# A change to a kernel

A Trainium2 kernel in raw Bass. Each change is traced through the code before it is run; then its result is given, and at the end why.

## The inputs

From the reference program:

~~~python
kernel_name = 'mk_macaron_d2_jaxref_r8_d0eea1'
~~~

The reference program's inputs, by name, type and shape:

~~~text
L0_attn_hidden_states: float32 [16, 512, 128]
L0_attn_Wq: float32 [128, 128]
L0_attn_bq: float32 [128]
L0_attn_Wk: float32 [128, 128]
L0_attn_bk: float32 [128]
L0_attn_Wv: float32 [128, 128]
L0_attn_bv: float32 [128]
L0_attn_Wo: float32 [128, 128]
L0_attn_bo: float32 [128]
L0_attn_ln_w: float32 [128]
L0_attn_ln_b: float32 [128]
L0_ffn_W: float32 [128, 128]
L0_ffn_b: float32 [128]
L0_ffn_V_r: float32 [128, 32]
L0_ffn_C: float32 [128, 32]
L1_attn_Wq: float32 [128, 128]
L1_attn_bq: float32 [128]
L1_attn_Wk: float32 [128, 128]
L1_attn_bk: float32 [128]
L1_attn_Wv: float32 [128, 128]
L1_attn_bv: float32 [128]
L1_attn_Wo: float32 [128, 128]
L1_attn_bo: float32 [128]
L1_attn_src_blocks: int32 [3]
L1_attn_tgt_blocks: int32 [3]
L1_ffn_gate_w: float32 [8, 128]
L1_ffn_w1: float32 [8, 128, 128]
L1_ffn_w2: float32 [8, 128, 128]
L1_ffn_w3: float32 [8, 128, 128]
L1_ffn_w1s: float32 [1, 128, 128]
L1_ffn_w2s: float32 [1, 128, 128]
L1_ffn_w3s: float32 [1, 128, 128]
~~~

## The kernel

This version passes the check below. Parts that the changes do not touch are left out, as marked.

~~~python
from contextlib import ExitStack
import numpy as np
import concourse.bass as bass
from concourse import mybir
F32 = mybir.dt.float32
F32R = mybir.dt.float32r
I32 = mybir.dt.int32
U32 = mybir.dt.uint32
ALU = mybir.AluOpType
ACT = mybir.ActivationFunctionType
AX_X = mybir.AxisListType.X
P = 128
NB = 16
S = 512
TC = S // P
NH = 16
HD = P // NH
NG = 4
ROWS = 32
NE = 8
EX = NE + 1
HALF = S // 2
MASK_BLOCK = 64
NJ = S // MASK_BLOCK
TOKENS_OF_BLOCK = MASK_BLOCK // NH
EPS = 1e-5
RSQRT_GUESS = float(0x5F3759DF)
ADD0 = 3 * HD
VW = HD + 1
NX = 5
QUADS = 3
B_ST = 0
B_SM = 2
B_UT = 4
B_SIDE, SIDES = 5, 3
WIN = 8
TURN = 12 * WIN
SM_AT = (0, 1, 2, 3, 5, 6, 8, 9)
JOB = 10
UNIT = 1.75
S1_AT = (0, 8, 24, 40)
S2_AT = (48, 64, 80, 88)
S2_MAX_AT = (31, 42, 63, 73)
L1_AT = (16, 32, 56, 72)
L1_MAX_AT = (0, 10, 21, 52)
SIDE_EVENTS = frozenset("ffn_xt ffn_y p0_xt p0_qkv p0_op turn state rows o_t o_y m_xt m_logits m_gt m_gu m_down "
                        "p1_xt p1_qkv p1_op".split())
HOP = 0.8
LAG = {
    "act": {n: HOP for n in "st ffn_xt p0_xt p1_xt o_t m_xt p0_op p1_op state m_gt m_gu".split()},
    "dve": {**{n: HOP for n in "sm ffn_y p0_qkv p1_qkv turn rows o_y m_logits m_down m_probs".split()},
            "m_gu": 2 * HOP},
    "pool": {**{n: HOP for n in "ffn_stats p0_stats p1_stats m_stats p0_sums p0_hi p1_hi m_index".split()},
             "turn": 2 * HOP},
    "sp": {"m_gt": 2 * HOP, "p1_values": HOP},
    "pe": {},
}
class Timeline:
    def __init__(self):
        self.marks = []
    def at(self, pos, name, *args):
        self.marks.append((pos, len(self.marks), name, args))
    def close(self):
        self.no, self.use, count, numbered = {}, {}, {}, []
        ends, uses, moved = [-1e9] * SIDES, [0] * SIDES, {}
        marks = sorted(self.marks, key=lambda m: m[:2], reverse=True)
        def put_back(mark):
            at = len(marks)
            while at and marks[at - 1][:2] < mark[:2]:
                at -= 1
            marks.insert(at, mark)
        while marks:
            pos, i, name, args = marks.pop()
            key = (name,) + args
            if name in SIDE_EVENTS:
                half = moved.get(key[:-1]) if name == "m_down" and args[-1] else None
                if half is not None:
                    bank, first = half
                    if pos < first + 0.7:
                        put_back((first + 0.7, i, name, args))
                        continue
                else:
                    bank = min(range(SIDES), key=lambda k: ends[k])
                    if pos < ends[bank] + 0.15:
                        put_back((ends[bank] + 0.15, i, name, args))
                        continue
                    self.use[key] = bank, uses[bank]
                    uses[bank] += 1
                    if name == "m_down":
                        moved[key[:-1]] = bank, pos
                ends[bank] = pos + (1e6 if name == "m_down" and half is None else 0) + \
                    max(LAG[e].get(name, 0) for e in ("act", "dve"))
            n = count[name] = count.get(name, -1) + 1
            self.no[key] = n
            numbered.append((pos, i, name, args, n))
        self.order = {e: sorted(numbered, key=lambda m: (m[0] + lag.get(m[2], 0), m[1])) for e, lag in LAG.items()}
        return self
def window(t, start, kind, b, g):
    for i in range(WIN):
        t.at(start + i, "st", kind, b, g, i)
    for kc in range(TC):
        t.at(start + 2 * kc + 3.3, "pv", kind, b, g, kc)
    t.at(start + 10.2, "uts", kind, b, g)
    t.at(start + 11.2, "turn", kind, b, g)
    if kind == "S1":
        t.at(start + 14.2, "state", b, g)
def max_job(t, start, kind, b, g):
    seen = [0, 0]
    for slot in SM_AT:
        half = (start + slot + 1) % 2
        t.at(start + slot + 0.01, "sm", kind, b, g, half, seen[half])
        seen[half] += 1
    t.at(start + JOB + 0.6, "mx", kind, b, g)
    t.at(start + JOB + 1.2, "rows", kind, b, g)
def ffn_events(t, start, b, k):
    t.at(start, "ffn_stats", b, k)
    t.at(start + 1.4, "ffn_xt", b, k)
    t.at(start + 2.4, "ffn_bias", b, k)
    t.at(start + 4.2, "ffn_y", b, k)
def moe_events(t, start, units, b, k):
    t.at(start, "m_stats", b, k)
    t.at(start + 1.4, "m_xt", b, k)
    t.at(start + 3.8, "m_logits", b, k)
    t.at(start + 5.2, "m_probs", b, k)
    t.at(start + 7, "m_index", b, k)
    t.at(start + 9.2, "m_gt", b, k)
    for e in range(EX):
        t.at(units + 2 * UNIT * e - 2, "m_xe", b, k, e)
        for h in range(2):
            t.at(units + UNIT * (2 * e + h) + 0.5, "m_gu", b, k, e, h)
    for tc in range(TC):
        for part in range(2):
            t.at(units + 2 * UNIT * EX + 1.4 + 2 * tc + part, "m_down", b, k, tc, part)
def moe_length():
    return 2 * UNIT * EX + 10
def timeline():
    t = Timeline()
    for b in range(NB):
        t0 = b * TURN
        t.at(t0 - 60, "load", b)
        ffn_events(t, t0 - 37, b, 0)
        p = t0 - 30.5
        t.at(p, "p0_stats", b)
        t.at(p + 1.4, "p0_xt", b)
        t.at(p + 4, "p0_res", b)
        for tc in range(TC):
            t.at(p + 4.6 + tc, "p0_qkv", b, tc)
        t.at(p + 9.4, "p0_squares", b)
        t.at(p + 11.5, "p0_sums", b)
        for i in range(2):
            t.at(p + 17 + i, "p0_hi", b, i)
        for g, at in enumerate((-11, -9, -5, 2)):
            for i in range(2):
                t.at(t0 + at + i + 0.4, "p0_op", b, g, i)
        for g in range(NG):
            window(t, t0 + S1_AT[g], "S1", b, g)
            window(t, t0 + S2_AT[g], "S2", b, g)
            max_job(t, t0 + S2_MAX_AT[g], "S2", b, g)
            window(t, t0 + 2 * TURN + L1_AT[g], "L1", b, g)
            max_job(t, t0 + 2 * TURN + L1_MAX_AT[g], "L1", b, g)
        o = t0 + TURN + 5
        t.at(o + 0.4, "o_t", b, 0)
        t.at(o + 1.9, "o_y", b, 0)
        ffn_events(t, o + 3.2, b, 1)
        moe_events(t, o + 8.5, t0 + TURN + 30, b, 0)
        p = t0 + TURN + 72
        t.at(p, "p1_stats", b)
        t.at(p + 1.4, "p1_xt", b)
        t.at(p + 2.4, "p1_res", b)
        for tc in range(TC):
            t.at(p + 4.2 + tc, "p1_qkv", b, tc)
        t.at(p + 8, "p1_values", b)
        for i in range(2):
            t.at(p + 8.2 + i, "p1_hi", b, i)
            for n in range(TC):
                t.at(p + 11.4 + 4 * i + n, "p1_op", b, n, i)
        o = t0 + 2 * TURN + 85
        t.at(o + 0.4, "o_t", b, 1)
        t.at(o + 1.9, "o_y", b, 1)
        if b < NB - 2:
            units = t0 + 3 * TURN + 72
            moe_events(t, t0 + 3 * TURN + 54, units, b, 1)
        else:
            units = o + (17 if b == NB - 1 else 27)
            moe_events(t, o + 3.2, units, b, 1)
        t.at(units + moe_length(), "store", b)
    return t.close()
def signals(nc, ctx, names):
    return {n: ctx.enter_context(nc.semaphore(n)) for n in names.split()}
def build(nc, x, ffn_wT, ffn_vT, ffn_cT, ffn_b, wqkv0, bqkv0, wo0, bo0, lnw, lnb,
          wqkv1, bqkv1, wo1, bo1, src, tgt, gateT, w13, w2, ident, consts, out):
    line = timeline()
    order, no, use = line.order, line.no, line.use
    with ExitStack() as ctx:
        def sb(name, shape, dt=F32):
            return ctx.enter_context(nc.sbuf_tensor(name, shape, dt))
        ps = ctx.enter_context(nc.psum_tensor("ps", [P, 8, 512], F32))
        gates_dram = [nc.dram_tensor(f"gates_dram{i}", [EX * S], F32).ap() for i in range(2)]
        id_sb = sb("id_sb", [P, P])
        con = sb("con", [P, 25])
        weff = sb("weff", [P, P])
        wqkv = [sb(f"wqkv_{i}", [P, 3 * P]) for i in range(2)]
        bqkv = [sb(f"bqkv_{i}", [P, 3 * P]) for i in range(2)]
        wo = [sb(f"wo_{i}", [P, P]) for i in range(2)]
        bo = [sb(f"bo_{i}", [P, P]) for i in range(2)]
        bffn = sb("bffn", [P, P])
        gate_w = sb("gate_w", [P, NE])
        w13_sb = sb("w13_sb", [P, EX, 2, P])
        w2_sb = sb("w2_sb", [P, EX, P])
        maskb = sb("maskb", [P, NJ])
        X = [sb(f"X{i}", [P, TC, P]) for i in range(NX)]
        xT_a = sb("xT_a", [P, S])
        xT_b = sb("xT_b", [P, S])
        xT_m = [sb(f"xT_m{i}", [P, S]) for i in range(2)]
        O = [sb(f"O{i}", [P, TC, P]) for i in range(2)]
        OT = xT_b
        stack0 = [sb(f"stack0{n}", [P, TC * NH, ROWS]) for n in "kq"]
        stack1 = [sb(f"stack1{n}", [P, NH * TC, ROWS]) for n in "kq"]
        qstack = sb("qstack", [P, TC * NG, ROWS])
        kT = [sb(f"kT{i}", [P, NG * S], F32R) for i in range(2)]
        qT = [sb(f"qT{i}", [P, NG * S], F32R) for i in range(2)]
        v_sb = [[sb(f"v{a}_{i}", [P, TC * NH * VW + ROWS - VW]) for i in range(2)] for a in range(2)]
        v_tok = sb("v_tok", [P, NH, TC, VW])
        qk = [sb(f"qk{i}", [P, TC, 2 * P]) for i in range(2)]
        probs = sb("probs", [P, QUADS, NG, S])
# ... lines 226 to 236 left out
        G = sb("G", [P, EX * S])
        gT = sb("gT", [EX, S])
        xe = [sb(f"xe{i}", [P, S]) for i in range(2)]
        th = [sb(f"th{i}", [P, HALF]) for i in range(2)]
        hid = sb("hid", [P, EX, S])
        lg = sb("lg", [P, TC, NE])
        lmax = sb("lmax", [P, TC])
# ... lines 244 to 248 left out
        pick = [sb(f"pick{i}", [P, TC, NE]) for i in range(2)]
        gate = sb("gate", [P, TC, EX])
        loaded = ctx.enter_context(nc.semaphore("loaded"))
        zeroed = ctx.enter_context(nc.semaphore("zeroed"))
        prep = ctx.enter_context(nc.semaphore("prep"))
        weff_psum = ctx.enter_context(nc.semaphore("weff_psum"))
        folded = ctx.enter_context(nc.semaphore("folded"))
# ... lines 256 to 262 left out
        hit = pr[:, 0:3, :]
        w13_flat = w13_sb[:].rearrange("p e k d -> p (e k d)")
        loads = [
            (id_sb[:], ident), (con[:], consts), (weff[:], ffn_wT), (vT, ffn_vT), (cT, ffn_cT),
            (wqkv[0][:], wqkv0), (wqkv[1][:], wqkv1), (wo[0][:], wo0), (wo[1][:], wo1),
            (lnw_sb, lnw), (lnb_sb, lnb), (gate_w[:], gateT), (w13_flat, w13), (w2_sb[:], w2),
# ... lines 269 to 273 left out
        with nc.Block() as setup:
            @setup.sync
            def _(sp):
                for dst, source in loads:
                    sp.dma_start(dst, source).then_inc(loaded, 16)
                sp.wait_ge(loaded, 16 * len(loads))
            @setup.gpsimd
            def _(pool):
                zero = [stack0[0][:], stack0[1][:], qstack[:], mx[:], v_tok[:],
                        v_sb[0][0][:], v_sb[0][1][:], v_sb[1][0][:], v_sb[1][1][:]]
                for t in zero:
                    nc.gpsimd.memset(t, 0.0).then_inc(zeroed, 1)
                pool.wait_ge(zeroed, len(zero))
                ones = [stack0[0][:, :, ADD0:ADD0 + 1], v_tok[:, :, :, HD:HD + 1]]
                ones += [v[:, 0:TC * NH * VW].rearrange("p (x e) -> p x e", e=VW)[:, :, HD:HD + 1] for v in v_sb[0]]
                for t in ones:
                    nc.gpsimd.memset(t, 1.0).then_inc(zeroed, 1)
            @setup.tensor
            def _(pe):
                pe.wait_ge(loaded, 16 * len(loads))
                nc.tensor.matmul(ps[:, 0, 0:P], vT, cT, start=True, stop=True).then_inc(weff_psum, 1)
                pe.wait_ge(prep, 5)
                nc.tensor.matmul(ps[:, 1, 0:P], cmat, weff[:], start=True, stop=True)
                nc.tensor.matmul(ps[:, 1, P:P + NE], cmat, gate_w[:], start=True, stop=True)
                nc.tensor.matmul(ps[:, 1, HALF:S], cmat, w13_flat[:, 4 * S:4 * S + HALF], start=True, stop=True)
                nc.tensor.matmul(ps[:, 2, 0:3 * P], cmat, scaled, start=True, stop=True)
                nc.tensor.matmul(ps[:, 3, 0:3 * P], lnb_sb.to_broadcast([P, P]), wqkv[0][:], start=True, stop=True)
                nc.tensor.matmul(ps[:, 0, 0:3 * P], cmat, wqkv[1][:], start=True, stop=True)
                for i in range(4):
                    ins = nc.tensor.matmul(ps[:, 4 + i, :], cmat, w13_flat[:, i * S:(i + 1) * S], start=True, stop=True)
                ins.then_inc(folded, 1)
            @setup.vector
            def _(dve):
                n = [0]
                def link(ins):
                    n[0] += 1
                    ins.then_inc(prep, 1)
                    dve.wait_ge(prep, n[0])
                scale = float(HD) ** -0.5
                dve.wait_ge(loaded, 16 * len(loads))
                link(nc.vector.tensor_scalar(cmat, id_sb[:], -1.0 / P, None, ALU.add))
                link(nc.vector.tensor_scalar(scaled, wqkv[0][:], lnw_sb, None, ALU.mult))
                link(nc.vector.tensor_scalar(wqkv[1][:, 0:P], wqkv[1][:, 0:P], scale, None, ALU.mult))
# ... lines 317 to 323 left out
                for r in range(3):
# ... lines 325 to 328 left out
                    link(nc.vector.tensor_scalar(hit[:, r, :], hit[:, r, :], pairs_f[:, 0, r:r + 1], None, ALU.mult))
                    link(nc.vector.tensor_tensor(maskb[:], con[:, 0:NJ] if r == 0 else maskb[:], hit[:, r, :],
                                                 ALU.max))
                link(nc.vector.tensor_scalar(maskb[:], maskb[:], -1.0, 1e9, ALU.add, ALU.mult))
                for tile, row in zip(stack1, (con[:, NJ:2 * NJ], maskb[:])):
# ... lines 334 to 341 left out
                for i in range(4):
                    link(nc.vector.tensor_copy(w13_flat[:, i * S:(i + 1) * S], ps[:, 4 + i, :]))
                link(nc.vector.tensor_copy(w13_flat[:, 4 * S:4 * S + HALF], ps[:, 1, HALF:S]))
        x_loaded = [ctx.enter_context(nc.semaphore(f"x_loaded{i}")) for i in range(2)]
        stored = [ctx.enter_context(nc.semaphore(f"stored{i}")) for i in range(2)]
        side_full = [ctx.enter_context(nc.semaphore(f"side_full{i}")) for i in range(SIDES)]
        side_read = [ctx.enter_context(nc.semaphore(f"side_read{i}")) for i in range(SIDES)]
        gates_in = [ctx.enter_context(nc.semaphore(f"gates_in{i}")) for i in range(3)]
        sem = signals(nc, ctx, "dve_step pool_step "
# ... lines 351 to 354 left out
                               "p1_var p1_r p1_res p1_hi p1_lo v_moved "
                               "m_var m_r m_shifted m_exped m_indexed m_gated gates_out m_xe m_tanh")
        o_part = (sem["o0_part"], sem["o1_part"])
        x_dram = x.rearrange("b (c p) d -> b p c d", p=P)
        out_dram = out.rearrange("b (c p) d -> b p c d", p=P)
        def side_bank(key):
            return ps[:, B_SIDE + use[key][0], :]
        def filled(key):
            return side_full[use[key][0]], use[key][1] + 1
        def read(key):
            return side_read[use[key][0]], use[key][1] + 1
        def full_signal(key):
            return side_full[use[key][0]]
        def read_signal(key):
            return side_read[use[key][0]]
        def tok(b):
            return X[b % NX]
        def window_no(kind, b, g):
            return no[("uts", kind, b, g)]
        def job_no(kind, b, g):
            return no[("mx", kind, b, g)]
        def run_no(b, k):
            return no[("m_stats", b, k)]
        def layer(kind):
            return 1 if kind == "L1" else 0
        def values_of(kind, b):
            return v_sb[layer(kind)][b % 2]
        def x_ready(b, k):
            if k == 0:
                return x_loaded[b % 2], 16 * (b // 2 + 1)
            return sem["o_added"], no[("o_y", b, 0)] + 1
        def moe_x_ready(b, k):
            if k == 0:
                return sem["ffn_done"], no[("ffn_y", b, 1)] + 1
            return sem["o_added"], no[("o_y", b, 1)] + 1
        gu_of = {no[key]: key for key in use if key[0] == "m_gu"}
        def play(engine, steps):
            for _, _, name, args, n in order[engine]:
                if name in steps:
                    steps[name](n, *args)
        block = ctx.enter_context(nc.Block())
        @block.sync
        def _(sp):
            def load(n, b):
                if b >= NX:
                    sp.wait_ge(stored[(b - NX) % 2], 16 * ((b - NX) // 2 + 1))
                sp.dma_start(tok(b)[:], x_dram[b]).then_inc(x_loaded[b % 2], 16)
            def m_gt(n, b, k):
                sp.wait_ge(*read(("m_gt", b, k)))
                sp.dma_start(gates_dram[n % 2].rearrange("(e s) -> e s", e=EX), gT[:]).then_inc(sem["gates_out"], 16)
                sp.wait_ge(sem["gates_out"], 16 * (n + 1))
                if n:
                    sp.wait_ge(sem["m_xe"], EX * n)
                for c in range(3):
                    cols = slice(c * 3 * S, (c + 1) * 3 * S)
                    sp.dma_start(G[:, cols], gates_dram[n % 2][cols].partition_broadcast(P)).then_inc(gates_in[c], 16)
            def p1_values(n, b):
                sp.wait_ge(*read(("p1_qkv", b, TC - 1)))
                v = v_sb[1][b % 2][:, 0:TC * NH * VW].rearrange("p (k g x) -> p k g x", k=TC, g=NG)
                source = v_tok[:].rearrange("p (k q) c e -> p k q (c e)", q=NG)
                for g in range(NG):
                    for q in range(NG):
                        sp.dma_start(v[ROWS * q:ROWS * (q + 1), :, g, :],
                                     source[ROWS * g:ROWS * (g + 1), :, q, :]).then_inc(sem["v_moved"], 16)
            def store(n, b):
                sp.wait_ge(*read(("m_down", b, 1, TC - 1, 0)))
                sp.dma_start(out_dram[b], tok(b)[:]).then_inc(stored[b % 2], 16)
            play("sp", dict(load=load, m_gt=m_gt, p1_values=p1_values, store=store))
            for i in range(2):
                sp.wait_ge(stored[i], 16 * (NB // 2))
        @block.tensor
        def _(pe):
            def take_side(key):
                if use[key][1]:
                    pe.wait_ge(side_read[use[key][0]], use[key][1])
                return side_bank(key)
            def turn_chunks(key, blocks):
                bank = take_side(key)
                for i, t in enumerate(blocks):
                    ins = nc.tensor.transpose(bank[:, i * P:(i + 1) * P], t, id_sb[:])
                ins.then_inc(full_signal(key), 1)
            def project(key, xT, weight, width):
                bank = take_side(key)
                for tc in range(TC):
                    ins = nc.tensor.matmul(bank[:, tc * width:(tc + 1) * width], xT[:, tc * P:(tc + 1) * P], weight,
                                           start=True, stop=True)
                ins.then_inc(full_signal(key), 1)
            def token_chunks(b):
                return [tok(b)[:, tc, :] for tc in range(TC)]
            def ffn_xt(n, b, k):
                pe.wait_ge(*x_ready(b, k))
                turn_chunks(("ffn_xt", b, k), token_chunks(b))
            def ffn_y(n, b, k):
                pe.wait_ge(*read(("ffn_xt", b, k)))
                project(("ffn_y", b, k), xT_a, weff[:], P)
            def p0_xt(n, b):
                pe.wait_ge(sem["ffn_done"], no[("ffn_y", b, 0)] + 1)
                turn_chunks(("p0_xt", b), token_chunks(b))
            def p1_xt(n, b):
                pe.wait_ge(*read(("m_down", b, 0, TC - 1, 0)))
                turn_chunks(("p1_xt", b), token_chunks(b))
            def qkv(key, xT, a, tc):
                bank = take_side(key)
                nc.tensor.matmul(bank[:, 0:3 * P], xT[:, tc * P:(tc + 1) * P], wqkv[a][:],
                                 start=True, stop=True).then_inc(full_signal(key), 1)
            def p0_qkv(n, b, tc):
                pe.wait_ge(*read(("p0_xt", b)))
                qkv(("p0_qkv", b, tc), xT_a, 0, tc)
            def p1_qkv(n, b, tc):
                pe.wait_ge(*read(("p1_xt", b)))
                qkv(("p1_qkv", b, tc), xT_b, 1, tc)
            def p0_op(n, b, g, i):
                pe.wait_ge(sem["p0_lo"], 2 * b + i + 1)
                turn_chunks(("p0_op", b, g, i),
                            [stack0[i][:, tc * NH + NG * g:tc * NH + NG * (g + 1), :] for tc in range(TC)])
            def p1_op(n, b, c, i):
                pe.wait_ge(sem["p1_lo"], 2 * b + i + 1)
                turn_chunks(("p1_op", b, c, i), [stack1[i][:, TC * h:TC * (h + 1), :] for h in range(NG * c, NG * c + NG)])
            def st(n, kind, b, g, i):
                a = layer(kind)
                if i == 0 and kind == "S1":
                    pe.wait_ge(*read(("p0_op", b, g, 1)))
                elif i == 0:
                    pe.wait_ge(sem["rows_added"], job_no(kind, b, g) + 1)
                if n:
                    pe.wait_ge(sem["exp_done"], n)
                for h in range(2):
                    j, kc = 2 * (i % 2) + h, i // 2
                    rows = slice(ROWS * j, ROWS * (j + 1))
                    nc.tensor.matmul(ps[:, B_ST + h, :],
                                     kT[a][rows, g * S + kc * P:g * S + (kc + 1) * P], qT[a][rows, g * S:(g + 1) * S],
                                     start=True, stop=True).then_inc(sem["st_ready"], 1)
            def pv(n, kind, b, g, kc):
                w = window_no(kind, b, g)
                v = values_of(kind, b)
                if kc == 0:
                    if kind == "S1":
                        pe.wait_ge(*read(("p0_qkv", b, TC - 1)))
                    if kind == "L1":
                        pe.wait_ge(sem["v_moved"], 16 * 16 * (b + 1))
                    if w:
                        pe.wait_ge(sem["ut_copied"], w)
                pe.wait_ge(sem["exp_done"], 2 * (n + 1))
                for j in range(NG):
                    at = (kc * NH + NG * g + j) * VW
                    ins = nc.tensor.matmul(ps[ROWS * j:ROWS * (j + 1), B_UT, :], v[:, at:at + ROWS],
                                           probs[:, n % QUADS, j, :], start=(kc == 0), stop=(kc == TC - 1))
                ins.then_inc(sem["pv_done"], 1)
            def turn(n, kind, b, g):
                pe.wait_ge(sem["ut_copied"], n + 1)
                turn_chunks(("turn", kind, b, g), [uts[:, tc * P:(tc + 1) * P] for tc in range(TC)])
            def state(n, b, g):
                pe.wait_ge(sem["state_lo"], n + 1)
                turn_chunks(("state", b, g), [qstack[:, NG * tc:NG * (tc + 1), :] for tc in range(TC)])
            def sm(n, kind, b, g, half, tc):
                a = layer(kind)
                if n % (2 * TC) == 0 and a == 0:
                    pe.wait_ge(*read(("state", b, g)))
                elif n % (2 * TC) == 0:
                    pe.wait_ge(*read(("p1_op", b, TC - 1, 0)))
                    pe.wait_ge(*read(("p1_op", b, TC - 1, 1)))
                if n:
                    pe.wait_ge(sem["sm_read"], n)
                for h in range(2):
                    j = 2 * half + h
                    rows = slice(ROWS * j, ROWS * (j + 1))
                    nc.tensor.matmul(ps[:, B_SM + h, :], qT[a][rows, g * S + tc * P:g * S + (tc + 1) * P],
                                     kT[a][rows, g * S:(g + 1) * S], start=True, stop=True).then_inc(sem["sm_ready"], 1)
            def rows(n, kind, b, g):
                pe.wait_ge(sem["mx_ready"], n + 1)
                turn_chunks(("rows", kind, b, g), [mx[:, NG * tc:NG * (tc + 1), :] for tc in range(TC)])
            def o_t(n, b, a):
                pe.wait_ge(o_part[a], NG * (b + 1))
                turn_chunks(("o_t", b, a), [O[a][:, tc, :] for tc in range(TC)])
            def o_y(n, b, a):
                pe.wait_ge(*read(("o_t", b, a)))
                project(("o_y", b, a), OT, wo[a][:], P)
            def m_xt(n, b, k):
                pe.wait_ge(*moe_x_ready(b, k))
                turn_chunks(("m_xt", b, k), token_chunks(b))
            def m_logits(n, b, k):
                pe.wait_ge(*read(("m_xt", b, k)))
                project(("m_logits", b, k), xT_m[n % 2], gate_w[:], NE)
            def m_gt(n, b, k):
                pe.wait_ge(sem["m_gated"], n + 1)
                bank = take_side(("m_gt", b, k))
                for tc in range(TC):
                    ins = nc.tensor.transpose(bank[0:EX, tc * P:(tc + 1) * P], gate[:, tc, :], id_sb[:])
                ins.then_inc(full_signal(("m_gt", b, k)), 1)
            def m_gu(n, b, k, e, h):
                run, key = run_no(b, k), ("m_gu", b, k, e, h)
                if h == 0:
                    pe.wait_ge(sem["m_xe"], EX * run + e + 1)
                bank = take_side(key)
                source = xe[(EX * run + e) % 2][:, HALF * h:HALF * (h + 1)]
                for i in range(2):
                    ins = nc.tensor.matmul(bank[:, HALF * i:HALF * (i + 1)], w13_sb[:, e, i, :], source,
                                           start=True, stop=True)
                ins.then_inc(full_signal(key), 1)
            def m_down(n, b, k, tc, part):
                key = ("m_down", b, k, tc, 0)
                if part == 0:
                    pe.wait_ge(*read(("m_gu", b, k, NE, tc // 2)))
                    take_side(key)
                for e in ((0, 1, 2, 3, 4), (5, 6, 7, 8))[part]:
                    ins = nc.tensor.matmul(side_bank(key)[:, 0:P], hid[:, e, tc * P:(tc + 1) * P], w2_sb[:, e, :],
                                           start=(e == 0), stop=(e == EX - 1))
                if part == 1:
                    ins.then_inc(full_signal(key), 1)
            play("pe", dict(ffn_xt=ffn_xt, ffn_y=ffn_y, p0_xt=p0_xt, p0_qkv=p0_qkv, p0_op=p0_op, st=st, pv=pv, turn=turn,
                      state=state, sm=sm, rows=rows, o_t=o_t, o_y=o_y, m_xt=m_xt, m_logits=m_logits, m_gt=m_gt,
                      m_gu=m_gu, m_down=m_down, p1_xt=p1_xt, p1_qkv=p1_qkv, p1_op=p1_op))
        @block.scalar
        def _(act):
            def copy_out(key, dst):
                act.wait_ge(*filled(key))
                nc.scalar.activation(dst, side_bank(key), ACT.Copy).then_inc(read_signal(key), 1)
            def ffn_xt(n, b, k):
                copy_out(("ffn_xt", b, k), xT_a[:])
            def p0_xt(n, b):
                copy_out(("p0_xt", b), xT_a[:])
            def p1_xt(n, b):
                copy_out(("p1_xt", b), xT_b[:])
            def o_t(n, b, a):
                copy_out(("o_t", b, a), OT[:])
            def m_xt(n, b, k):
                if n >= 2:
                    act.wait_ge(sem["m_xe"], EX * (n - 1))
                copy_out(("m_xt", b, k), xT_m[n % 2][:])
            def p0_op(n, b, g, i):
                copy_out(("p0_op", b, g, i), (kT, qT)[i][0][:, g * S:(g + 1) * S])
            def p1_op(n, b, c, i):
                key = ("p1_op", b, c, i)
                dst = (kT, qT)[i][1][:].rearrange("p (g c t) -> p c g t", g=NG, c=NH)[:, NG * c:NG * (c + 1), :, :]
                act.wait_ge(*filled(key))
                nc.scalar.activation(dst, side_bank(key).rearrange("p (c g t) -> p c g t", c=NG, g=NG),
                                     ACT.Copy).then_inc(read_signal(key), 1)
            def st(n, kind, b, g, i):
                quad = n // 2
                if n % 2 == 0 and quad >= QUADS:
                    act.wait_ge(sem["pv_done"], quad - QUADS + 1)
                j = 2 * (n % 2)
                act.wait_ge(sem["st_ready"], 2 * (n + 1))
                nc.scalar.activation(probs[:, quad % QUADS, j:j + 2, :], ps[:, B_ST:B_ST + 2, :],
                                     ACT.Exp).then_inc(sem["exp_done"], 1)
            def uts_copy(n, kind, b, g):
                act.wait_ge(sem["pv_done"], TC * (n + 1))
                dst, source = uts[:], ps[:, B_UT, :]
                if kind == "L1":
                    dst = dst.rearrange("p (t c) -> p c t", c=NH)
                    source = source.rearrange("p (c t) -> p c t", c=NH)
                nc.scalar.activation(dst, source, ACT.Copy).then_inc(sem["ut_copied"], 1)
            def state(n, b, g):
                copy_out(("state", b, g), qT[0][:, g * S:(g + 1) * S])
            def m_probs(n, b, k):
                act.wait_ge(sem["m_shifted"], n + 1)
                nc.scalar.activation(el[:], el[:], ACT.Exp).then_inc(sem["m_exped"], 1)
            def m_gt(n, b, k):
                key = ("m_gt", b, k)
                act.wait_ge(*filled(key))
                if n:
                    act.wait_ge(sem["gates_out"], 16 * n)
                nc.scalar.activation(gT[:], side_bank(key)[0:EX, :], ACT.Copy).then_inc(read_signal(key), 1)
            def m_gu(n, b, k, e, h):
                key = ("m_gu", b, k, e, h)
                act.wait_ge(*filled(key))
                if n >= 2:
                    act.wait_ge(*read(gu_of[n - 2]))
                nc.scalar.activation(th[n % 2][:], side_bank(key)[:, 0:HALF], ACT.Tanh,
                                     scale=0.5).then_inc(sem["m_tanh"], 1)
            play("act", dict(ffn_xt=ffn_xt, p0_xt=p0_xt, p1_xt=p1_xt, o_t=o_t, m_xt=m_xt, p0_op=p0_op, p1_op=p1_op, st=st,
                      uts=uts_copy, state=state, m_probs=m_probs, m_gt=m_gt, m_gu=m_gu))
        @block.vector
        def _(dve):
            steps = [0]
            def link(ins):
                steps[0] += 1
                ins.then_inc(sem["dve_step"], 1)
                dve.wait_ge(sem["dve_step"], steps[0])
            def guess(y, v):
                return nc.vector.tensor_scalar(y.bitcast(I32), v.bitcast(I32), -0.5, RSQRT_GUESS, ALU.mult, ALU.add)
            def moments(b, mv):
                for tc in range(TC):
                    ins = nc.vector.bn_stats(stats[:, tc, :], tok(b)[:, tc, :])
                link(ins)
                for tc in range(TC):
                    ins = nc.vector.bn_aggr(mv[:, tc, :], stats[:, tc, :])
                link(ins)
            def norm_input(b, mv, nt, signal):
                moments(b, mv)
                link(nc.vector.tensor_scalar(nt[:, 0, :], mv[:, :, 1], EPS, None, ALU.add))
                guess(nt[:, 1, :], nt[:, 0, :]).then_inc(signal, 1)
            def ffn_stats(n, b, k):
                dve.wait_ge(*x_ready(b, k))
                norm_input(b, f_mv, f_n, sem["ffn_var"])
            def ffn_y(n, b, k):
                key = ("ffn_y", b, k)
                dve.wait_ge(sem["ffn_r"], n + 1)
                dve.wait_ge(sem["ffn_biased"], n + 1)
                dve.wait_ge(*filled(key))
                for tc in range(TC):
# ... lines 656 to 658 left out
                    if tc < TC - 1:
                        continue
                    ins.then_inc(read_signal(key), 1)
                dve.wait_ge(*read(key))
                dve.sem_inc(sem["ffn_done"], 1)
            def p0_stats(n, b):
                dve.wait_ge(sem["ffn_done"], no[("ffn_y", b, 0)] + 1)
                moments(b, p0_mv)
                nc.vector.tensor_scalar(p0_n[:, 0, 0:TC], p0_mv[:, :, 1], EPS, None, ALU.add)
                link(nc.vector.tensor_scalar(p0_n[:, 0, TC:2 * TC], p0_mv[:, :, 1], 1.0 + EPS, EPS * EPS,
                                             ALU.mult, ALU.add))
                guess(p0_n[:, 1, :], p0_n[:, 0, :]).then_inc(sem["p0_var"], 1)
            def qkv(key, a, tc, r, v_dst):
                dve.wait_ge(*filled(key))
                bank = side_bank(key)
                nc.vector.scalar_tensor_tensor(out=qk[a][:, tc, :], in0=bank[:, 0:2 * P], scalar=r,
                                               in1=bqkv[a][:, 0:2 * P], op0=ALU.mult, op1=ALU.add)
                nc.vector.scalar_tensor_tensor(out=v_dst, in0=bank[:, 2 * P:3 * P].rearrange("p (h d) -> p h d", d=HD),
                                               scalar=r, in1=bqkv[a][:, 2 * P:3 * P].rearrange("p (h d) -> p h d", d=HD),
                                               op0=ALU.mult, op1=ALU.add).then_inc(read_signal(key), 1)
            def p0_qkv(n, b, tc):
                if tc == 0:
                    dve.wait_ge(sem["p0_r"], b + 1)
                v = v_sb[0][b % 2][:, 0:TC * NH * VW].rearrange("p (k h e) -> p k h e", k=TC, h=NH)
                qkv(("p0_qkv", b, tc), 0, tc, p0_n[:, 1, TC + tc:TC + tc + 1], v[:, tc, :, 0:HD])
            def p0_sums(n, b):
                dve.wait_ge(sem["p0_squared"], b + 1)
                link(nc.vector.tensor_reduce(norm[:, 0, :].rearrange("p (x w) -> p x w", w=2),
                                             stack0[0][:, :, 0:2 * HD].rearrange("p x (w d) -> p x w d", d=HD),
                                             AX_X, ALU.add))
                link(nc.vector.tensor_scalar(norm[:, 0, :], norm[:, 0, :], 1e-24, None, ALU.max))
                guess(norm[:, 1, :], norm[:, 0, :]).then_inc(sem["p0_summed"], 1)
            def heads0(i):
                return stack0[i][:].rearrange("p (c h) e -> p c h e", c=TC)
            def heads1(i):
                return stack1[i][:].rearrange("p (h c) e -> p c h e", c=TC)
            def source_of(a, i):
                off = P if i == 0 else 0
                return qk[a][:, :, off:off + P].rearrange("p c (h d) -> p c h d", d=HD)
            def p0_hi(n, b, i):
                dve.wait_ge(sem["p0_unit"], b + 1)
                nc.vector.tensor_copy(heads0(i)[:, :, :, 0:HD].bitcast(F32R), source_of(0, i)).then_inc(sem["p0_hi"], 1)
            def p1_stats(n, b):
                dve.wait_ge(*read(("m_down", b, 0, TC - 1, 0)))
                norm_input(b, p1_mv, p1_n, sem["p1_var"])
            def p1_qkv(n, b, tc):
                if tc == 0:
                    dve.wait_ge(sem["p1_r"], b + 1)
                    if b:
                        dve.wait_ge(sem["v_moved"], 16 * 16 * b)
                qkv(("p1_qkv", b, tc), 1, tc, p1_n[:, 1, tc:tc + 1], v_tok[:, :, tc, 0:HD])
            def p1_hi(n, b, i):
                if i == 0:
                    dve.wait_ge(*read(("p1_qkv", b, TC - 1)))
                nc.vector.tensor_copy(heads1(i)[:, :, :, 0:HD].bitcast(F32R), source_of(1, i)).then_inc(sem["p1_hi"], 1)
            def turn(n, kind, b, g):
                key = ("turn", kind, b, g)
                bank = side_bank(key).rearrange("p (x e) -> p x e", e=ROWS)
                dve.wait_ge(*filled(key))
                link(nc.vector.reciprocal(rden[:], bank[:, :, HD]))
                inv = rden[:].unsqueeze(2).to_broadcast([P, TC * NG, HD])
                if kind == "S1":
                    nc.vector.tensor_tensor(st8[:], bank[:, :, 0:HD], inv, ALU.mult).then_inc(read_signal(key), 1)
                    dve.wait_ge(*read(key))
                    nc.vector.tensor_copy(qstack[:, :, 0:HD].bitcast(F32R), st8[:]).then_inc(sem["state_hi"], 1)
                    return
                a = layer(kind)
                heads = O[a][:].rearrange("p c (h d) -> p c h d", d=HD)
                heads = heads[:, :, NG * g:NG * g + NG, :] if a == 0 else heads[:, :, g:NH:NG, :]
                nc.vector.tensor_tensor(heads, bank[:, :, 0:HD].rearrange("p (c j) d -> p c j d", c=TC),
                                        inv.rearrange("p (c j) d -> p c j d", c=TC),
                                        ALU.mult).then_inc(read_signal(key), 1)
                dve.wait_ge(*read(key))
                dve.sem_inc(o_part[a], 1)
            def sm(n, kind, b, g, half, tc):
                dve.wait_ge(sem["sm_ready"], 2 * (n + 1))
                nc.vector.tensor_reduce(negmax[job_no(kind, b, g) % 2][:, tc, 2 * half:2 * half + 2],
                                        ps[:, B_SM:B_SM + 2, :], AX_X, ALU.max, negate=True).then_inc(sem["sm_read"], 1)
            def mx_fill(n, kind, b, g):
                dve.wait_ge(sem["sm_read"], 2 * TC * (n + 1))
                nc.vector.tensor_copy(mx[:, :, ADD0:ROWS],
                                      negmax[n % 2][:].rearrange("p c j -> p (c j)").unsqueeze(2)
                                      .to_broadcast([P, TC * NG, ROWS - ADD0])).then_inc(sem["mx_ready"], 1)
            def rows(n, kind, b, g):
                key = ("rows", kind, b, g)
                target = qT[layer(kind)][:, g * S:(g + 1) * S]
                dve.wait_ge(*filled(key))
                nc.vector.tensor_tensor(target, side_bank(key), target.bitcast(F32), ALU.add).then_inc(read_signal(key), 1)
                dve.wait_ge(*read(key))
                dve.sem_inc(sem["rows_added"], 1)
            def o_y(n, b, a):
                key = ("o_y", b, a)
                dve.wait_ge(sem[("p0_res", "p1_res")[a]], b + 1)
                dve.wait_ge(*filled(key))
                flat = tok(b)[:].rearrange("p c d -> p (c d)")
                nc.vector.tensor_tensor(flat, side_bank(key), flat, ALU.add).then_inc(read_signal(key), 1)
                dve.wait_ge(*read(key))
                dve.sem_inc(sem["o_added"], 1)
            def m_stats(n, b, k):
                dve.wait_ge(*moe_x_ready(b, k))
                norm_input(b, m_mv, m_n, sem["m_var"])
            def m_logits(n, b, k):
                key = ("m_logits", b, k)
                dve.wait_ge(sem["m_r"], n + 1)
                dve.wait_ge(*filled(key))
                r = m_n[:, 1, :].unsqueeze(2).to_broadcast([P, TC, NE])
                nc.vector.tensor_tensor(lg[:], side_bank(key)[:, 0:TC * NE].rearrange("p (c e) -> p c e", e=NE), r,
                                        ALU.mult).then_inc(read_signal(key), 1)
                dve.wait_ge(*read(key))
                link(nc.vector.tensor_reduce(lmax[:], lg[:], AX_X, ALU.max))
                nc.vector.tensor_tensor(el[:], lg[:], lmax[:].unsqueeze(2).to_broadcast([P, TC, NE]),
                                        ALU.subtract).then_inc(sem["m_shifted"], 1)
            def m_probs(n, b, k):
                dve.wait_ge(sem["m_exped"], n + 1)
                link(nc.vector.tensor_reduce(lmax[:], el[:], AX_X, ALU.add))
                link(nc.vector.reciprocal(lmax[:], lmax[:]))
                link(nc.vector.tensor_tensor(pr[:], el[:], lmax[:].unsqueeze(2).to_broadcast([P, TC, NE]), ALU.mult))
            def m_index(n, b, k):
# ... lines 777 to 787 left out
                ins.then_inc(sem["m_indexed"], 1)
            def m_gu(n, b, k, e, h):
                key = ("m_gu", b, k, e, h)
                dve.wait_ge(sem["m_tanh"], n + 1)
                link(nc.vector.scalar_tensor_tensor(out=th[n % 2][:], in0=th[n % 2][:], scalar=1.0,
                                                    in1=side_bank(key)[:, 0:HALF], op0=ALU.add, op1=ALU.mult))
                nc.vector.tensor_tensor(hid[:, e, HALF * h:HALF * (h + 1)], side_bank(key)[:, HALF:S], th[n % 2][:],
                                        ALU.mult).then_inc(read_signal(key), 1)
            def m_down(n, b, k, tc, part):
                if part == 0:
                    return
                key = ("m_down", b, k, tc, 0)
                dve.wait_ge(*filled(key))
                nc.vector.tensor_tensor(tok(b)[:, tc, :], side_bank(key)[:, 0:P], tok(b)[:, tc, :],
                                        ALU.add).then_inc(read_signal(key), 1)
# ... lines 803 to 806 left out
        def _(pool):
            steps = [0]
            def link(ins):
                steps[0] += 1
                ins.then_inc(sem["pool_step"], 1)
                pool.wait_ge(sem["pool_step"], steps[0])
            def newton(nt):
                v, y, t = nt[:, 0, :], nt[:, 1, :], nt[:, 2, :]
                for i in range(3):
                    link(nc.gpsimd.tensor_tensor(t, y, y, ALU.mult))
                    link(nc.gpsimd.tensor_tensor(t, t, v, ALU.mult))
                    link(nc.gpsimd.tensor_scalar(t, t, -0.5, 1.5, ALU.mult, ALU.add))
                    ins = nc.gpsimd.tensor_tensor(y, y, t, ALU.mult)
                    if i < 2:
                        link(ins)
                return ins
            def wide(tile):
                return tile[:].unsqueeze(1).to_broadcast([P, TC, P])
            def per_token(tile):
                return tile.unsqueeze(2).to_broadcast([P, TC, P])
            def ffn_stats(n, b, k):
                pool.wait_ge(sem["ffn_var"], n + 1)
                newton(f_n).then_inc(sem["ffn_r"], 1)
            def ffn_bias(n, b, k):
                pool.wait_ge(*filled(("ffn_xt", b, k)))
                nc.gpsimd.tensor_tensor(tok(b)[:], tok(b)[:], wide(bffn), ALU.add).then_inc(sem["ffn_biased"], 1)
            def p0_stats(n, b):
                pool.wait_ge(sem["p0_var"], b + 1)
                newton(p0_n).then_inc(sem["p0_r"], 1)
            def p0_res(n, b):
                pool.wait_ge(sem["p0_r"], b + 1)
                pool.wait_ge(*filled(("p0_xt", b)))
                nc.gpsimd.tensor_tensor(p0_m[:, 0, :], p0_mv[:, :, 0], p0_n[:, 1, 0:TC], ALU.mult)
                link(nc.gpsimd.tensor_scalar(p0_m[:, 1, :], p0_n[:, 1, 0:TC], 1.0, None, ALU.add))
                link(nc.gpsimd.tensor_tensor(tok(b)[:], tok(b)[:], per_token(p0_m[:, 1, :]), ALU.mult))
                link(nc.gpsimd.tensor_tensor(tok(b)[:], tok(b)[:], per_token(p0_m[:, 0, :]), ALU.subtract))
                nc.gpsimd.tensor_tensor(tok(b)[:], tok(b)[:], wide(bo[0]), ALU.add).then_inc(sem["p0_res"], 1)
            def qk_heads(a, i):
                off = P if i == 0 else 0
                return qk[a][:, :, off:off + P].rearrange("p c (h d) -> p c h d", d=HD)
            def heads0(i):
                return stack0[i][:].rearrange("p (c h) e -> p c h e", c=TC)
            def heads1(i):
                return stack1[i][:].rearrange("p (h c) e -> p c h e", c=TC)
            def p0_squares(n, b):
                pool.wait_ge(*read(("p0_qkv", b, TC - 1)))
                for i in range(2):
                    ins = nc.gpsimd.tensor_tensor(heads0(0)[:, :, :, HD * i:HD * (i + 1)], qk_heads(0, i), qk_heads(0, i),
                                                  ALU.mult)
                ins.then_inc(sem["p0_squared"], 1)
            def p0_sums(n, b):
                pool.wait_ge(sem["p0_summed"], b + 1)
                link(newton(norm))
                for i in range(2):
                    inv = norm[:, 1, :].rearrange("p (c h w) -> p c h w", c=TC, w=2)[:, :, :, i:i + 1] \
                        .to_broadcast([P, TC, NH, HD])
                    ins = nc.gpsimd.tensor_tensor(qk_heads(0, i), qk_heads(0, i), inv, ALU.mult)
                ins.then_inc(sem["p0_unit"], 1)
            def low_parts(stacked, source, i, signal):
                lo, dup = (HD, 2 * HD) if i == 0 else (2 * HD, HD)
                nc.gpsimd.tensor_tensor(stacked[:, :, :, lo:lo + HD].bitcast(F32R), source, stacked[:, :, :, 0:HD],
                                        ALU.subtract)
                nc.gpsimd.tensor_copy(stacked[:, :, :, dup:dup + HD], stacked[:, :, :, 0:HD]).then_inc(signal, 1)
            def p0_hi(n, b, i):
                pool.wait_ge(sem["p0_hi"], n + 1)
                low_parts(heads0(i), qk_heads(0, i), i, sem["p0_lo"])
            def p1_stats(n, b):
                pool.wait_ge(sem["p1_var"], b + 1)
                newton(p1_n).then_inc(sem["p1_r"], 1)
            def p1_res(n, b):
                pool.wait_ge(*filled(("p1_xt", b)))
                nc.gpsimd.tensor_tensor(tok(b)[:], tok(b)[:], wide(bo[1]), ALU.add).then_inc(sem["p1_res"], 1)
            def p1_hi(n, b, i):
                pool.wait_ge(sem["p1_hi"], n + 1)
                low_parts(heads1(i), qk_heads(1, i), i, sem["p1_lo"])
            def turn(n, kind, b, g):
                if kind == "S1":
                    m = no[("state", b, g)]
                    pool.wait_ge(sem["state_hi"], m + 1)
                    nc.gpsimd.tensor_tensor(qstack[:, :, 2 * HD:3 * HD].bitcast(F32R), st8[:], qstack[:, :, 0:HD],
                                            ALU.subtract)
                    nc.gpsimd.tensor_copy(qstack[:, :, HD:2 * HD], qstack[:, :, 0:HD]).then_inc(sem["state_lo"], 1)
            def m_stats(n, b, k):
                pool.wait_ge(sem["m_var"], n + 1)
                newton(m_n).then_inc(sem["m_r"], 1)
            def m_index(n, b, k):
                pool.wait_ge(sem["m_indexed"], n + 1)
                r = m_n[:, 1, :].unsqueeze(2)
                link(nc.gpsimd.tensor_tensor(pick[0][:], pick[0][:], pick[1][:], ALU.add))
                link(nc.gpsimd.tensor_tensor(pick[0][:], pick[0][:], pr[:], ALU.mult))
                nc.gpsimd.tensor_copy(gate[:, :, NE:EX], r)
                nc.gpsimd.tensor_tensor(gate[:, :, 0:NE], pick[0][:], r.to_broadcast([P, TC, NE]),
                                        ALU.mult).then_inc(sem["m_gated"], 1)
            def m_xe(n, b, k, e):
                run = run_no(b, k)
                if e == 0:
                    pool.wait_ge(*read(("m_xt", b, k)))
                if e % 3 == 0:
                    pool.wait_ge(gates_in[e // 3], 16 * (run + 1))
                if n >= 2:
                    pool.wait_ge(*filled(gu_of[2 * n - 3]))
                nc.gpsimd.tensor_tensor(xe[n % 2][:], xT_m[run % 2][:], G[:, e * S:(e + 1) * S],
                                        ALU.mult).then_inc(sem["m_xe"], 1)
            play("pool", dict(ffn_stats=ffn_stats, ffn_bias=ffn_bias, p0_stats=p0_stats, p0_res=p0_res, p0_squares=p0_squares,
                      p0_sums=p0_sums, p0_hi=p0_hi, p1_stats=p1_stats, p1_res=p1_res, p1_hi=p1_hi, turn=turn,
                      m_stats=m_stats, m_index=m_index, m_xe=m_xe))
def kernel(**inputs):
# ... lines 914 to 916 left out
    def cat(*ws):
        return np.ascontiguousarray(np.concatenate(ws, axis=-1))
# ... lines 919 to 925 left out
    consts = np.concatenate([static, own[:, None] == blocks, np.tile(blocks, (P, 1)), own[:, None]], 1)
# ... lines 927 to 942 left out
    args = {k: nc.dram_tensor(f"in_{k}", v.shape, mybir.dt.from_np(v.dtype), kind="ExternalInput").ap()
            for k, v in arrays.items()}
    shape = arrays["x"].shape
    args["out"] = nc.dram_tensor("out_0", shape, F32, kind="ExternalOutput").ap()
# ... lines 947 to 950 left out
~~~

## The check

Each version is built for the chip and then run in the instruction-level simulator with its race detector on. The run must end, and the outputs must be finite and agree with the reference within bounds. A version can fail by a data race, a semaphore race, a deadlock, NaN or inf, wrong values, a read of memory that it has not written, or a refusal by the build. The simulator fills memory that was never written with NaN and refuses most reads of bytes that still belong to an earlier tile.

## Change 1, to the kernel above

~~~diff
--- before.py
+++ after.py
@@ -43,8 +43,16 @@
 S2_MAX_AT = (31, 42, 63, 73)
 L1_AT = (16, 32, 56, 72)
 L1_MAX_AT = (0, 10, 21, 52)
+LAST = (NB - 1) * TURN
+L1_END = {NB - 2: tuple(LAST + TURN + i for i in (10, 20, 30, 40)), NB - 1: tuple(LAST + TURN + i for i in (90, 100, 110, 120))}
+L1_MAX_END = 14
+UNIT_END = 1.1
+OUT1_END = {NB - 2: LAST + TURN + 52, NB - 1: LAST + TURN + 132}
+MOE0_END = LAST + TURN + 24
+P1_END = LAST + TURN + 55
+MOE1_END = {NB - 3: LAST + TURN + 47, NB - 2: LAST + TURN + 76, NB - 1: LAST + TURN + 149}
 SIDE_EVENTS = frozenset("ffn_xt ffn_y p0_xt p0_qkv p0_op turn state rows o_t o_y m_xt m_logits m_gt m_gu m_down "
-                        "p1_xt p1_qkv p1_op".split())
+                        "p1_xt p1_qkv p1_op warm".split())
 HOP = 0.8
 LAG = {
     "act": {n: HOP for n in "st ffn_xt p0_xt p1_xt o_t m_xt p0_op p1_op state m_gt m_gu".split()},
@@ -85,6 +93,10 @@
                         put_back((ends[bank] + 0.15, i, name, args))
                         continue
                     self.use[key] = bank, uses[bank]
+                    if name == "warm":
+                        ends[bank] = pos + 0.3
+                        numbered.append((pos, i, name, args, count.setdefault(name, 0)))
+                        continue
                     uses[bank] += 1
                     if name == "m_down":
                         moved[key[:-1]] = bank, pos
@@ -98,6 +110,8 @@
 def window(t, start, kind, b, g):
     for i in range(WIN):
         t.at(start + i, "st", kind, b, g, i)
+        if b == 0 and kind != "L1" or b == 1 and kind == "S1" or b == NB - 1 and kind == "L1":
+            t.at(start + i + 0.5, "warm", kind, b, g, i)
     for kc in range(TC):
         t.at(start + 2 * kc + 3.3, "pv", kind, b, g, kc)
     t.at(start + 10.2, "uts", kind, b, g)
@@ -117,7 +131,7 @@
     t.at(start + 1.4, "ffn_xt", b, k)
     t.at(start + 2.4, "ffn_bias", b, k)
     t.at(start + 4.2, "ffn_y", b, k)
-def moe_events(t, start, units, b, k):
+def moe_events(t, start, units, unit, b, k):
     t.at(start, "m_stats", b, k)
     t.at(start + 1.4, "m_xt", b, k)
     t.at(start + 3.8, "m_logits", b, k)
@@ -125,14 +139,13 @@
     t.at(start + 7, "m_index", b, k)
     t.at(start + 9.2, "m_gt", b, k)
     for e in range(EX):
-        t.at(units + 2 * UNIT * e - 2, "m_xe", b, k, e)
+        t.at(units + 2 * unit * e - 2, "m_xe", b, k, e)
         for h in range(2):
-            t.at(units + UNIT * (2 * e + h) + 0.5, "m_gu", b, k, e, h)
+            t.at(units + unit * (2 * e + h) + 0.5, "m_gu", b, k, e, h)
     for tc in range(TC):
         for part in range(2):
-            t.at(units + 2 * UNIT * EX + 1.4 + 2 * tc + part, "m_down", b, k, tc, part)
-def moe_length():
-    return 2 * UNIT * EX + 10
+            t.at(units + 2 * unit * EX + 1.4 + 2 * tc + part, "m_down", b, k, tc, part)
+    return units + 2 * unit * EX + 10
 def timeline():
     t = Timeline()
     for b in range(NB):
@@ -156,14 +169,19 @@
             window(t, t0 + S1_AT[g], "S1", b, g)
             window(t, t0 + S2_AT[g], "S2", b, g)
             max_job(t, t0 + S2_MAX_AT[g], "S2", b, g)
-            window(t, t0 + 2 * TURN + L1_AT[g], "L1", b, g)
-            max_job(t, t0 + 2 * TURN + L1_MAX_AT[g], "L1", b, g)
+            at = L1_END[b][g] if b in L1_END else t0 + 2 * TURN + L1_AT[g]
+            window(t, at, "L1", b, g)
+            max_job(t, at - L1_MAX_END if b in L1_END else t0 + 2 * TURN + L1_MAX_AT[g], "L1", b, g)
         o = t0 + TURN + 5
         t.at(o + 0.4, "o_t", b, 0)
         t.at(o + 1.9, "o_y", b, 0)
         ffn_events(t, o + 3.2, b, 1)
-        moe_events(t, o + 8.5, t0 + TURN + 30, b, 0)
         p = t0 + TURN + 72
+        if b < NB - 1:
+            moe_events(t, o + 8.5, t0 + TURN + 30, UNIT, b, 0)
+        else:
+            moe_events(t, o + 8.5, MOE0_END, UNIT_END, b, 0)
+            p = P1_END
         t.at(p, "p1_stats", b)
         t.at(p + 1.4, "p1_xt", b)
         t.at(p + 2.4, "p1_res", b)
@@ -174,16 +192,15 @@
             t.at(p + 8.2 + i, "p1_hi", b, i)
             for n in range(TC):
                 t.at(p + 11.4 + 4 * i + n, "p1_op", b, n, i)
-        o = t0 + 2 * TURN + 85
+        o = OUT1_END.get(b, t0 + 2 * TURN + 85)
         t.at(o + 0.4, "o_t", b, 1)
         t.at(o + 1.9, "o_y", b, 1)
-        if b < NB - 2:
-            units = t0 + 3 * TURN + 72
-            moe_events(t, t0 + 3 * TURN + 54, units, b, 1)
+        if b < NB - 3:
+            end = moe_events(t, t0 + 3 * TURN + 54, t0 + 3 * TURN + 72, UNIT, b, 1)
         else:
-            units = o + (17 if b == NB - 1 else 27)
-            moe_events(t, o + 3.2, units, b, 1)
-        t.at(units + moe_length(), "store", b)
+            units = MOE1_END[b]
+            end = moe_events(t, max(o + 3.2, units - 16), units, UNIT_END, b, 1)
+        t.at(end, "store", b)
     return t.close()
 def signals(nc, ctx, names):
     return {n: ctx.enter_context(nc.semaphore(n)) for n in names.split()}
@@ -428,6 +445,9 @@
                 if use[key][1]:
                     pe.wait_ge(side_read[use[key][0]], use[key][1])
                 return side_bank(key)
+            def warm(n, kind, b, g, i):
+                nc.tensor.matmul(take_side(("warm", kind, b, g, i))[:, 0:HALF], id_sb[:], w13_sb[:, 0, :, :],
+                                 start=True, stop=True)
             def turn_chunks(key, blocks):
                 bank = take_side(key)
                 for i, t in enumerate(blocks):
@@ -561,7 +581,7 @@
                                            start=(e == 0), stop=(e == EX - 1))
                 if part == 1:
                     ins.then_inc(full_signal(key), 1)
-            play("pe", dict(ffn_xt=ffn_xt, ffn_y=ffn_y, p0_xt=p0_xt, p0_qkv=p0_qkv, p0_op=p0_op, st=st, pv=pv, turn=turn,
+            play("pe", dict(warm=warm, ffn_xt=ffn_xt, ffn_y=ffn_y, p0_xt=p0_xt, p0_qkv=p0_qkv, p0_op=p0_op, st=st, pv=pv, turn=turn,
                       state=state, sm=sm, rows=rows, o_t=o_t, o_y=o_y, m_xt=m_xt, m_logits=m_logits, m_gt=m_gt,
                       m_gu=m_gu, m_down=m_down, p1_xt=p1_xt, p1_qkv=p1_qkv, p1_op=p1_op))
         @block.scalar
~~~

### Trace

1. Hunks in order.
 - Constants: tail positions for L1, the second output, MoE and P1. "warm" joins `SIDE_EVENTS`.
 - `close`: a warm takes a side bank for 0.3 without raising `uses`.
 - `window`: warms for batches 0, 1 and NB-1.
 - `moe_events`: takes a `unit` and returns its end.
 - `timeline`: tail batches use the new starts. These move use of `hid`, `G`, `xT_m`, `m_n`, `kT[1]` and `qT[1]`.
 - Tensor engine: `warm` writes 256 columns of a side bank. `play` registers it.

2. Warm operands. `id_sb[:]` is [128,128], `w13_sb[:, 0, :, :]` is [128,2,128] (256 moving columns), and the output is 256 fp32 columns of one bank. Both inputs are in SBUF and were written in setup. The moving limit of 512 and the one-bank limit are met.

3. Can a warm overwrite a bank still being read? `take_side` waits for `side_read` to reach `use[key][1]`, the count of earlier real uses. `uses[bank]` is not raised, so the next real user waits for the same value and is issued later on the tensor queue. For example, after uses 0 to 4, warm and successor both wait for 5. The tensor order sorts by the `(pos, i)` with which `close` numbered the events, so both orders agree. An open `m_down` bank has its end at about 1e6, so a warm avoids it. This closes on `if use[key][1]: pe.wait_ge(...)`.

4. Numbering. The warm branch does `continue` before `self.no`, and nothing looks up `no` for a warm. `gu_of` filters on "m_gu". Harmless.

5. Tail positions: TURN = 96, LAST = 1440, LAST+TURN = 1536.
 - L1 of batch 14 starts at 1546, 1556, 1566, 1576; its max jobs at 1532, 1542, 1552, 1562.
 - L1 of batch 15 starts at 1626 to 1656; its jobs at 1612 to 1642.
 - Jobs last ten units and do not overlap, nor do windows. `rows` comes at start+11.2, which is 2.8 before its window.

6. Could `sm` precede the `p1_op` it waits for on the tensor queue? For batch 14, p = 1512 and the last `p1_op` is at 1530.4, against 1532.01. For batch 15, p = 1591 and the last is at 1609.4, against 1612.01. The order holds unless put-backs exceed 1.6, which the light bank load at that point makes unlikely.

7. Is `kT[1]` overwritten too early? Batch 15's first `p1_op` is at 1602.4; batch 14's last `st` is at 1583. The scalar copy waits for the transpose, which the tensor queue puts after that `st`. The Trainium skill's TensorE page states that matmuls complete in program order. Closed.

8. MoE runs in the tail, in order:
 - (12,1): units 1512 to 1543.5, `m_down` to 1551.9.
 - (15,0): stats 1549.5, units 1560, end 1560 + 2*1.1*9 = 1579.8.
 - (13,1): stats max(1528.2, 1567) = 1567, units 1583.
 - (14,1): stats 1596, units 1612.
 - (15,1): stats 1671.2, units 1685.

9. Is `m_n` rewritten while Pool still reads it? `m_stats` of (13,1) is at 1567 on the vector queue; the first `m_gu` of (15,0) is there at 1560.5+1.6 = 1562.1. That `m_gu` follows the tanh, the matmul and `m_xe`, which Pool issues after `m_index`. For `G`, the sync queue waits for `m_xe >= EX*n`. For `xT_m`, `m_xt` waits for `EX*(n-1)`. These close.

10. `hid` is one buffer for all runs: `hid = sb("hid", [P, EX, S])`. Are a run's `m_down` reads finished before the next run's writes?
 - In the old schedule, (b,0) ended its `m_down` at t0+165.9 and the next run's units began at t0+168, so there was no overlap.
 - Now `m_down` of (15,0) stands at 1579.8+1.4+2*tc+part: tc0 at 1581.2 and 1582.2, tc1 at 1583.2 and 1584.2, tc2 at 1585.2 and 1586.2, tc3 at 1587.2 and 1588.2.
 - `m_gu` of (13,1) stands at 1583+0.5+1.1*(2e+h): e0h0 1583.5, e0h1 1584.6, e1h0 1585.7, e1h1 1586.8, e2h0 1587.9.
 - The two runs interleave.

11. Do put-backs separate them? Call the banks A, B, C.
 - Around 1576: `m_gu` k=14 (1575.9) takes C to 1577.5, `m_gt` (1576.2) A to 1577.0, k=15 (1577.0) B to 1578.6, `turn` (1577.2) A to 1578.0, k=16 (1578.1) C to 1579.7, k=17 (1579.2) A to 1580.8.
 - tc0 takes B to 1583.0. tc1 at 1583.2 takes C. e0h0 takes A to 1585.1. tc1's second part closes C at 1585.0. e0h1 at 1584.6 takes B.
 - tc2 at 1585.2 takes C, since 1585.0+0.15 is below it.
 - No event shifts. No warm falls here: the batch 15 windows start at 1626.

12. First pair: e0h0 writes `hid[:, 0, 0:256]`. The readers tc0 (1581.2) and tc1 (1583.2) precede that `m_gu` on the tensor queue, and the vector write follows its result. Ordered.

13. Second pair: e0h1 writes `hid[:, 0, 256:512]` through `nc.vector.tensor_tensor(hid[:, e, HALF * h:HALF * (h + 1)], ...)`. The reader is tc2 part 0 of (15,0), which reads `hid[:, 0, 256:384]` and is queued after the e0h1 matmul.
 - The vector write waits for `m_tanh`, whose scalar step waits for `filled` of e0h1 and for the read of the `m_gu` two earlier. Neither waits for `m_down` tc2.
 - Vector order there: tc1's `m_down` (1585.0), e0h0 (1585.1), e0h1 (1586.2), tc2's `m_down` (1587.0). The wait for tc2's fill comes after the write.
 - The reader waits for `read(m_gu 15,0,NE,1)` and for bank C's earlier read, tc1's `m_down`. Neither orders it with the write.
 - So a tensor read and a vector write of the same SBUF bytes are unordered. The tensor queue may read run (13,1)'s value in run (15,0)'s sum. tc2 against e1h0 does not collide (other half); tc3 at 1587.2 collides with e0h1 and with e1h1 (1586.8).

14. The other tail hand-overs: (12,1) to (15,0) leaves 1551.9 before 1560.5. (13,1) ends at 1611.2, before 1612.5. (14,1) ends at 1640.2, before 1685.5. Only the (15,0) to (13,1) hand-over overlaps.

15. Weighing. The warm writes close by the bank count and no cycle of waits appears. The `hid` overlap follows from printed constants and no semaphore orders it, so a race detector should report it whatever the timing; wrong values would be only its consequence. The forecast is a data race on `hid`.

Verdict before the run: it fails with a data race (chance of passing: 4 in 100).

### Result

The version failed with a data race.

~~~text
RaceCondition: Single-core race (core 0)
WRITE(hid) without proper synchronization with prior op READ(hid) which is PE instruction #13774, but this WRITE is only synchronized with PE instructions through #13773.
Prior Instruction I-21535 :  PE Matmult wait:S[side_read2]>=578 out=[dt.float32@ps_set+3584:[[4096, 128], [1, 128]]] in=[dt.float32@w2_sb_set:[[1152, 128], [1, 128]], dt.float32@hid_set+256:[[4608, 128], [1, 128]]] start_tensor_calc=True stop_tensor_calc=False tile_size=(128, 128) tile_position=(0, 0) 
Current Instruction I-38837 : DVE TensorTensor wait:S[dve_step]>=1232 out=[dt.float32@hid_set+256:[[4608, 128], [1, 256]]] in=[dt.float32@ps_set+3328:[[4096, 128], [1, 256]], dt.float32@th1_set:[[256, 128], [1, 256]]] op=AluOpType.mult  update:S[side_read1]++1
~~~

## Trying a fix

Step 13 already found this fault. The READ of hid_set+256 is the tensor queue's `m_down`, and the WRITE of 256 columns is `m_gu` (h=1) on the vector queue. A repair by start positions must queue every run's `m_gu` after its predecessor's `m_down`, so the run that follows `(13,1)` moves too.

~~~diff
--- before.py
+++ after.py
@@ -51,5 +51,5 @@
 MOE0_END = LAST + TURN + 24
 P1_END = LAST + TURN + 55
-MOE1_END = {NB - 3: LAST + TURN + 47, NB - 2: LAST + TURN + 76, NB - 1: LAST + TURN + 149}
+MOE1_END = {NB - 3: LAST + TURN + 53, NB - 2: LAST + TURN + 82, NB - 1: LAST + TURN + 149}
 SIDE_EVENTS = frozenset("ffn_xt ffn_y p0_xt p0_qkv p0_op turn state rows o_t o_y m_xt m_logits m_gt m_gu m_down "
                         "p1_xt p1_qkv p1_op warm".split())
~~~

Run (13,1) now has its first `m_gu` at 1589.5, after 1588.2; its `m_down` ends at 1617.2, before 1618.5 of (14,1), which ends at 1646.2. The tensor queue and the fill semaphore then order each `hid` write. The risk is bank load: `m_gu` meets batch 15's `p1_op` until 1608.2, about 2.5 of three banks, and a put-back above 2.6 would reach `sm` at 1612.01. That seems unlikely; a hidden second fault remains possible. Chance of passing: 80 in 100.

The patched version passed the check.

The pass confirms in the simulator that later starts for (13,1) and (14,1) close the `hid` race and that their new places bring no fault; the patched version was not run on a chip. The patch is a cure and gives up the overlap of (15,0)'s `m_down` with (13,1)'s `m_gu`. The try's "every run's `m_gu`" is too strong: step 12 shows e0h0 ordered although queued before tc2. Only a write to bytes that the earlier run has still to read must follow that read; tc1's part 1, which reads experts 5 to 8 of the first half, is also queued after e0h0 and shares no bytes with its write.

## Why change 1 failed

`hid` is a single buffer, so a vector write of one expert's half must wait for the earlier run's last `m_down` matmul that reads those bytes, or for a matmul queued after it. The Trainium skill's TensorE page states that matmuls complete in program order, so that wait then covers every reader. In the passing kernel only the start positions put the matmuls in that order: t0+165.9 before t0+168.

A chip is harmed too. tc3 part 0 waits for a bank read that the vector queue issues after the e0h1 write, so it reads the other run's values.

The trace in hindsight. The forecast was right, with the reported pair. Steps 10 and 13 decided it.

Step 11 says "No event shifts". At 1587.2 both tc3 and batch 14's last `turn` (1576+11.2) ask for a bank; the ends are C 1587.0, A 1587.3, B 1588.4, so one is put back to 1587.45. The reported pair is unaffected.

The patched version's pass settles, in the simulator, that the warm accesses and the remaining tail hand-overs raise no fault.

To carry over. When a change moves start positions in a schedule whose buffer is protected only by queue order, compute the last read of one run and the first write of the next for every hand-over of that buffer.
